# l1_attn: later slots for turning, projecting and normalising the attended rows of the previous batch across TensorE, ScalarE and VectorE

A Trainium2 kernel in raw Bass, reviewed for correctness before it was run.

## The reference

~~~python
import numpy as np
import jax
import jax.numpy as jnp
def _softmax(x, axis=-1):
    return jax.nn.softmax(x, axis=axis)
def _gelu(x):
    return jax.nn.gelu(x, approximate=True)
def _silu(x):
    return jax.nn.silu(x)
def _sigmoid(x):
    return jax.nn.sigmoid(x)
def _layernorm(x, axis=-1, eps=1e-05):
    m = jnp.mean(x, axis=axis, keepdims=True)
    v = jnp.var(x, axis=axis, keepdims=True)
    return (x - m) / jnp.sqrt(v + eps)
def _scatter_add(tgt, idx, src, axis=0):
    return tgt.at[idx].add(src)
def _segment_sum(src, seg, n):
    return jax.ops.segment_sum(src, seg, n)
kernel_name = 'mk_macaron_d2_jaxref_r8_7c55b8'
def setup_inputs(seed: int=0):
    np.random.seed(seed)
    _w = jnp.asarray
    def _L0_attn_setup():
        import jax, jax.numpy as jnp
        import numpy as np
        from jax.lax import associative_scan
        B, S, D, F, G = (4, 512, 128, 512, 32)
        EPS = 1e-06
        def _gate_loop(k, v, q, a):
            kv = (k * v).astype(jnp.complex64)
            def op(e1, e2):
                a1, x1 = e1
                a2, x2 = e2
                return (a1 * a2, a2 * x1 + x2)
            _, h = associative_scan(op, (a, kv), axis=1)
            return q.astype(jnp.complex64) * h
        def _layernorm(x, scale, bias):
            mu = jnp.mean(x, axis=-1, keepdims=True)
            var = jnp.mean(jnp.square(x - mu), axis=-1, keepdims=True)
            return (x - mu) * jax.lax.rsqrt(var + EPS) * scale + bias
        def _groupnorm_complex(y, scale, bias):
            b, s, d = y.shape
            yr = y.reshape(b, s, G, d // G)
            mean = jnp.mean(yr, axis=(1, 3), keepdims=True)
            mean2 = jnp.mean(yr.real ** 2 + yr.imag ** 2, axis=(1, 3), keepdims=True)
            var = mean2 - (mean.real ** 2 + mean.imag ** 2)
            yn = (yr - mean) * jax.lax.rsqrt(var + EPS)
            return yn.reshape(b, s, d) * scale + bias
        key = jax.random.key(seed)
        ks = jax.random.split(key, 16)
        xn = lambda k, shp: jax.random.normal(k, shp, jnp.float32) / np.sqrt(shp[0])
        return {'x': jax.random.normal(ks[0], (B, S, D), jnp.float32), 'Wq': xn(ks[1], (D, D)), 'Wk': xn(ks[2], (D, D)), 'Wv': xn(ks[3], (D, D)), 'Wa': xn(ks[4], (D, 2 * D)), 'Wg': xn(ks[5], (D, D)), 'Wo': xn(ks[6], (D, D)), 'gn_scale': jnp.ones((D,), jnp.float32), 'gn_bias': jnp.zeros((D,), jnp.float32), 'ln1_scale': jnp.ones((D,), jnp.float32), 'ln1_bias': jnp.zeros((D,), jnp.float32), 'W1': xn(ks[7], (D, F)), 'b1': jax.random.normal(ks[8], (F,), jnp.float32) * 1e-06, 'W2': xn(ks[9], (F, D)), 'b2': jax.random.normal(ks[10], (D,), jnp.float32) * 1e-06, 'ln2_scale': jnp.ones((D,), jnp.float32), 'ln2_bias': jnp.zeros((D,), jnp.float32)}
    _L0_attn_in = _L0_attn_setup()
    def _L0_ffn_setup():
        import jax, jax.numpy as jnp
        import numpy as np
        TOPK = 2
        EPS = 1e-06
        key = jax.random.key(seed)
        ks = jax.random.split(key, 8)
        b, t, d, h, n = (2, 128, 128, 256, 16)
        x = jax.random.normal(ks[0], (b, t, d), dtype=jnp.float32)
        router_w = jax.random.normal(ks[1], (n, d), dtype=jnp.float32) * (1.0 / np.sqrt(d))
        router_bias = jnp.zeros((n,), dtype=jnp.float32)
        bank_mag = jax.random.normal(ks[2], (n, d, h), dtype=jnp.float32) * (1.0 / np.sqrt(d))
        bank_freq = jax.random.uniform(ks[3], (n, d, h), dtype=jnp.float32, minval=0.5, maxval=2.0) * (1.0 / np.sqrt(d))
        bank_phase = jax.random.uniform(ks[4], (n, h), dtype=jnp.float32, minval=-0.3, maxval=0.3)
        bank_down = jax.random.normal(ks[5], (n, h, d), dtype=jnp.float32) * (1.0 / np.sqrt(h))
        norm_w = jnp.ones((d,), dtype=jnp.float32)
        return {'x': x, 'router_w': router_w, 'router_bias': router_bias, 'bank_mag': bank_mag, 'bank_freq': bank_freq, 'bank_phase': bank_phase, 'bank_down': bank_down, 'norm_w': norm_w}
    _L0_ffn_in = _L0_ffn_setup()
    def _L1_attn_setup():
        import jax, jax.numpy as jnp
        import numpy as np
        B, T, DIM, H = (2, 256, 128, 16)
        HD = DIM // H
        def _custom_softmax(a):
            a = jnp.clip(a, -100.0, 100.0)
            m = jnp.max(a, axis=-1, keepdims=True)
            e = jnp.exp(a - m)
            p = e / (jnp.sum(e, axis=-1, keepdims=True) + 1e-06)
            p = p + 1e-08
            return p / jnp.sum(p, axis=-1, keepdims=True)
        key = jax.random.key(seed)
        k1, k2, k3 = jax.random.split(key, 3)
        x = jax.random.normal(k1, (B, T, DIM), dtype=jnp.float32)
        w_qkv = jax.random.normal(k2, (3 * DIM, DIM), dtype=jnp.float32) / np.sqrt(DIM)
        w_proj = jax.random.normal(k3, (DIM, DIM), dtype=jnp.float32) / np.sqrt(DIM)
        return {'x': x, 'w_qkv': w_qkv, 'w_proj': w_proj}
    _L1_attn_in = _L1_attn_setup()
    def _L1_ffn_setup():
        import jax, jax.numpy as jnp
        import numpy as np
        E = 8
        K = 2
        R = 64
        ALPHA = 128.0
        SCALING = ALPHA / R
        key = jax.random.key(seed)
        k0, k1, k2, k3 = jax.random.split(key, 4)
        B, S, D = (4, 512, 128)
        x = jax.random.normal(k0, (B, S, D), jnp.float32)
        Wg = jax.random.normal(k1, (E, D), jnp.float32) * 0.02
        bg = jnp.zeros((E,), jnp.float32)
        W1 = jax.random.normal(k2, (E, R, D), jnp.float32) * (1.0 / np.sqrt(D))
        W2 = jax.random.normal(k3, (E, D, R), jnp.float32) * 0.02
        return {'x': x, 'Wg': Wg, 'bg': bg, 'W1': W1, 'W2': W2}
    _L1_ffn_in = _L1_ffn_setup()
    _d = {'L0_attn_x': _L0_attn_in['x'], 'L0_attn_Wq': _L0_attn_in['Wq'], 'L0_attn_Wk': _L0_attn_in['Wk'], 'L0_attn_Wv': _L0_attn_in['Wv'], 'L0_attn_Wa': _L0_attn_in['Wa'], 'L0_attn_Wg': _L0_attn_in['Wg'], 'L0_attn_Wo': _L0_attn_in['Wo'], 'L0_attn_gn_scale': _L0_attn_in['gn_scale'], 'L0_attn_gn_bias': _L0_attn_in['gn_bias'], 'L0_attn_ln1_scale': _L0_attn_in['ln1_scale'], 'L0_attn_ln1_bias': _L0_attn_in['ln1_bias'], 'L0_attn_W1': _L0_attn_in['W1'], 'L0_attn_b1': _L0_attn_in['b1'], 'L0_attn_W2': _L0_attn_in['W2'], 'L0_attn_b2': _L0_attn_in['b2'], 'L0_attn_ln2_scale': _L0_attn_in['ln2_scale'], 'L0_attn_ln2_bias': _L0_attn_in['ln2_bias'], 'L0_ffn_router_w': _L0_ffn_in['router_w'], 'L0_ffn_router_bias': _L0_ffn_in['router_bias'], 'L0_ffn_bank_mag': _L0_ffn_in['bank_mag'], 'L0_ffn_bank_freq': _L0_ffn_in['bank_freq'], 'L0_ffn_bank_phase': _L0_ffn_in['bank_phase'], 'L0_ffn_bank_down': _L0_ffn_in['bank_down'], 'L0_ffn_norm_w': _L0_ffn_in['norm_w'], 'L1_attn_w_qkv': _L1_attn_in['w_qkv'], 'L1_attn_w_proj': _L1_attn_in['w_proj'], 'L1_ffn_Wg': _L1_ffn_in['Wg'], 'L1_ffn_bg': _L1_ffn_in['bg'], 'L1_ffn_W1': _L1_ffn_in['W1'], 'L1_ffn_W2': _L1_ffn_in['W2']}
    _x0 = _d['L0_attn_x']
    _d['L0_attn_x'] = jax.random.normal(jax.random.fold_in(jax.random.key(seed), 1), (32, 256, 128), dtype=_x0.dtype)
    del _x0
    return _d
def reference(L0_attn_x, L0_attn_Wq, L0_attn_Wk, L0_attn_Wv, L0_attn_Wa, L0_attn_Wg, L0_attn_Wo, L0_attn_gn_scale, L0_attn_gn_bias, L0_attn_ln1_scale, L0_attn_ln1_bias, L0_attn_W1, L0_attn_b1, L0_attn_W2, L0_attn_b2, L0_attn_ln2_scale, L0_attn_ln2_bias, L0_ffn_router_w, L0_ffn_router_bias, L0_ffn_bank_mag, L0_ffn_bank_freq, L0_ffn_bank_phase, L0_ffn_bank_down, L0_ffn_norm_w, L1_attn_w_qkv, L1_attn_w_proj, L1_ffn_Wg, L1_ffn_bg, L1_ffn_W1, L1_ffn_W2):
    def _L0_attn_ref(x, Wq, Wk, Wv, Wa, Wg, Wo, gn_scale, gn_bias, ln1_scale, ln1_bias, W1, b1, W2, b2, ln2_scale, ln2_bias):
        import jax, jax.numpy as jnp
        import numpy as np
        from jax.lax import associative_scan
        B, S, D, F, G = (4, 512, 128, 512, 32)
        EPS = 1e-06
        def _gate_loop(k, v, q, a):
            kv = (k * v).astype(jnp.complex64)
            def op(e1, e2):
                a1, x1 = e1
                a2, x2 = e2
                return (a1 * a2, a2 * x1 + x2)
            _, h = associative_scan(op, (a, kv), axis=1)
            return q.astype(jnp.complex64) * h
        def _layernorm(x, scale, bias):
            mu = jnp.mean(x, axis=-1, keepdims=True)
            var = jnp.mean(jnp.square(x - mu), axis=-1, keepdims=True)
            return (x - mu) * jax.lax.rsqrt(var + EPS) * scale + bias
        def _groupnorm_complex(y, scale, bias):
            b, s, d = y.shape
            yr = y.reshape(b, s, G, d // G)
            mean = jnp.mean(yr, axis=(1, 3), keepdims=True)
            mean2 = jnp.mean(yr.real ** 2 + yr.imag ** 2, axis=(1, 3), keepdims=True)
            var = mean2 - (mean.real ** 2 + mean.imag ** 2)
            yn = (yr - mean) * jax.lax.rsqrt(var + EPS)
            return yn.reshape(b, s, d) * scale + bias
        q = x @ Wq
        k = x @ Wk
        v = x @ Wv
        a = x @ Wa
        a_real, a_imag = jnp.split(a, 2, axis=-1)
        a_c = a_real + 1j * a_imag
        mag = jnp.abs(a_c)
        phase = jnp.angle(a_c)
        a_c = jax.nn.sigmoid(mag) * jnp.exp(1j * phase)
        g = (x @ Wg).astype(jnp.complex64)
        y = _gate_loop(k, v, q, a_c)
        y = _groupnorm_complex(y, gn_scale, gn_bias)
        silu_g = g / (1.0 + jnp.exp(-g))
        y = y * silu_g
        y = (y @ Wo.astype(jnp.complex64)).real
        x = _layernorm(x + y, ln1_scale, ln1_bias)
        h = jax.nn.gelu(x @ W1 + b1)
        out = x + (h @ W2 + b2)
        return _layernorm(out, ln2_scale, ln2_bias)
    def _L0_ffn_ref(x, router_w, router_bias, bank_mag, bank_freq, bank_phase, bank_down, norm_w):
        import jax, jax.numpy as jnp
        import numpy as np
        TOPK = 2
        EPS = 1e-06
        b, t, d = x.shape
        scores = jnp.einsum('btd,nd->btn', x, router_w) + router_bias
        topv, topi = jax.lax.top_k(scores, TOPK)
        weights = jax.nn.softmax(topv, axis=-1)
        fx = x.reshape(b * t, d)
        mag = jnp.einsum('td,ndh->tnh', fx, bank_mag)
        freq = jnp.einsum('td,ndh->tnh', fx, bank_freq)
        hidden = jnp.tanh(mag) * jnp.cos(jax.nn.softplus(freq) + 0.1 + bank_phase[None, :, :])
        out_all = jnp.einsum('tnh,nhd->tnd', hidden, bank_down)
        ti = topi.reshape(b * t, TOPK)
        sel = jnp.take_along_axis(out_all, ti[:, :, None], axis=1)
        out = jnp.einsum('tkd,tk->td', sel, weights.reshape(b * t, TOPK)).reshape(b, t, d)
        out = out * jax.lax.rsqrt(jnp.mean(out * out, axis=-1, keepdims=True) + EPS) * norm_w
        return out
    def _L1_attn_ref(x, w_qkv, w_proj):
        import jax, jax.numpy as jnp
        import numpy as np
        B, T, DIM, H = (2, 256, 128, 16)
        HD = DIM // H
        def _custom_softmax(a):
            a = jnp.clip(a, -100.0, 100.0)
            m = jnp.max(a, axis=-1, keepdims=True)
            e = jnp.exp(a - m)
            p = e / (jnp.sum(e, axis=-1, keepdims=True) + 1e-06)
            p = p + 1e-08
            return p / jnp.sum(p, axis=-1, keepdims=True)
        b, t, c = x.shape
        scale = HD ** (-0.5)
        qkv = jnp.einsum('btc,oc->bto', x, w_qkv)
        qkv = qkv.reshape(b, t, 3, H, HD)
        q = jnp.transpose(qkv[:, :, 0], (0, 2, 1, 3))
        k = jnp.transpose(qkv[:, :, 1], (0, 2, 1, 3))
        v = jnp.transpose(qkv[:, :, 2], (0, 2, 1, 3))
        attn = jnp.einsum('bhqd,bhkd->bhqk', q, k) * scale
        causal = jnp.tril(jnp.ones((t, t), dtype=bool))
        attn = jnp.where(causal, attn, -jnp.inf)
        attn = _custom_softmax(attn)
        out = jnp.einsum('bhqk,bhkd->bhqd', attn, v)
        out = jnp.transpose(out, (0, 2, 1, 3)).reshape(b, t, c)
        return jnp.einsum('btc,oc->bto', out, w_proj)
    def _L1_ffn_ref(x, Wg, bg, W1, W2):
        import jax, jax.numpy as jnp
        import numpy as np
        E = 8
        K = 2
        R = 64
        ALPHA = 128.0
        SCALING = ALPHA / R
        orig_shape = x.shape
        D = orig_shape[-1]
        xf = x.reshape(-1, D)
        logits = xf @ Wg.T + bg
        top_gates, top_idx = jax.lax.top_k(logits, K)
        top_gates = jax.nn.softmax(top_gates, axis=-1)
        h = jax.nn.gelu(jnp.einsum('nd,erd->enr', xf, W1), approximate=False)
        eout = SCALING * jnp.einsum('enr,edr->ned', h, W2)
        sel = jnp.take_along_axis(eout, top_idx[:, :, None], axis=1)
        out = jnp.sum(top_gates[:, :, None] * sel, axis=1)
        return out.reshape(orig_shape)
    x = L0_attn_x
    x = x + 0.5 * _L0_ffn_ref(_layernorm(x, axis=-1), L0_ffn_router_w, L0_ffn_router_bias, L0_ffn_bank_mag, L0_ffn_bank_freq, L0_ffn_bank_phase, L0_ffn_bank_down, L0_ffn_norm_w)
    x = x + _L0_attn_ref(_layernorm(x, axis=-1), L0_attn_Wq, L0_attn_Wk, L0_attn_Wv, L0_attn_Wa, L0_attn_Wg, L0_attn_Wo, L0_attn_gn_scale, L0_attn_gn_bias, L0_attn_ln1_scale, L0_attn_ln1_bias, L0_attn_W1, L0_attn_b1, L0_attn_W2, L0_attn_b2, L0_attn_ln2_scale, L0_attn_ln2_bias)
    x = x + 0.5 * _L0_ffn_ref(_layernorm(x, axis=-1), L0_ffn_router_w, L0_ffn_router_bias, L0_ffn_bank_mag, L0_ffn_bank_freq, L0_ffn_bank_phase, L0_ffn_bank_down, L0_ffn_norm_w)
    x = x + 0.5 * _L1_ffn_ref(_layernorm(x, axis=-1), L1_ffn_Wg, L1_ffn_bg, L1_ffn_W1, L1_ffn_W2)
    x = x + _L1_attn_ref(_layernorm(x, axis=-1), L1_attn_w_qkv, L1_attn_w_proj)
    x = x + 0.5 * _L1_ffn_ref(_layernorm(x, axis=-1), L1_ffn_Wg, L1_ffn_bg, L1_ffn_W1, L1_ffn_W2)
    return x
_drawn_inputs = setup_inputs
def setup_inputs(seed=0):
    import zlib
    import numpy as np
    out = dict(_drawn_inputs(seed))
    spreads = {'L0_attn_gn_scale': (1.0, 0.2),
     'L0_attn_gn_bias': (0.0, 0.1),
     'L0_attn_ln1_scale': (1.0, 0.2),
     'L0_attn_ln1_bias': (0.0, 0.1),
     'L0_attn_ln2_scale': (1.0, 0.2),
     'L0_attn_ln2_bias': (0.0, 0.1),
     'L0_ffn_router_bias': (0.0, 0.1),
     'L0_ffn_norm_w': (1.0, 0.2),
     'L1_ffn_bg': (0.0, 0.1)}
    factors = {}
    for name, (base, spread) in spreads.items():
        noise = np.random.default_rng([zlib.crc32(name.encode()), seed]).standard_normal(out[name].shape)
        drawn = base * np.exp(spread * noise) if base else spread * noise
        out[name] = jnp.asarray(drawn.astype(out[name].dtype))
    for name, factor in factors.items():
        out[name] = (out[name] * factor).astype(out[name].dtype)
    return out
~~~

## The kernel before

This version passed the check below.

Parts that the change does not touch are left out, as marked.

~~~python
from contextlib import ExitStack
import concourse.bass as bass
from concourse import mybir
F32 = mybir.dt.float32
BF16 = mybir.dt.bfloat16
I32 = mybir.dt.int32
U32 = mybir.dt.uint32
ALU = mybir.AluOpType
ACT = mybir.ActivationFunctionType
AX = mybir.AxisListType
P = 128
D = 128
B, T = 32, 256
N = B * T
TILES = N // P
GROUP = 4
GW = GROUP * D
GROUPS = TILES // GROUP
LN_EPS = 1e-5
EPS = 1e-6
MAGIC = 1.5 * 2.0 ** 23
PI = 3.141592653589793
TURN = 6.283185
E0, H0 = 16, 256
UNITS = 144
BATCH = 4
NBATCH = UNITS // BATCH
PADDED = UNITS + 2 * BATCH
SLOTS = PADDED * P
DW = D + 1
CLEAR = 8
E1, R1 = 8, 64
ER = E1 * R1
FF = 512
GN_GROUP = 4
HEADS, HD = 16, 8
VW = HD + 1
SEM0 = 120
NEG = -1e30
ALL = ("l0_ffn", "l0_attn", "l0_ffn", "l1_ffn", "l1_attn", "l1_ffn")
def macaron_kernel(nc, a, out, stages=ALL):
# ... lines 42 to 46 left out
    def dram(n, shape, dt=F32):
        return nc.dram_tensor(uniq(n), shape, dt, kind="Internal").ap()
# ... lines 49 to 55 left out
    with ctx:
        def sb(n, shape, dt=F32):
            return ctx.enter_context(nc.sbuf_tensor(uniq(n), shape, dt))
        stage_sems = []
        def semaphore(n):
            stage_sems.append(nc.alloc_semaphore(name=uniq(n), num=SEM0 + len(stage_sems)))
            return stage_sems[-1]
        def gather_semaphore(n):
            return nc.alloc_semaphore(name=uniq(n))
        def end_stage():
            nc.all_engine_barrier(sems_to_clear=range(SEM0, SEM0 + len(stage_sems)))
            for s in stage_sems:
                nc.release_semaphore(s)
            stage_sems.clear()
        X = sb("X", [P, TILES * D])
        XW = sb("XW", [P, TILES * DW])
        XN = XW[:, 0:TILES * D]
# ... lines 73 to 89 left out
        MV = sb("MV", [P, TILES * 2])
# ... lines 91 to 97 left out
        with ExitStack() as st:
            raw = {}
            for n, shape in (("rw", [E0, D]), ("gw", [E1, D]), ("w1", [P, 4, D]), ("w2", [D, ER]),
                             ("qkv", [P, 3, D]), ("proj", [D, D])):
                raw[n] = st.enter_context(nc.sbuf_tensor(uniq("raw_" + n), shape, F32))
            turned = [st.enter_context(nc.psum_tensor(uniq("turned"), [P, 512], F32)) for _ in range(4)]
            s_in = semaphore("s_in")
            s_const = semaphore("s_const")
            s_id = semaphore("s_id")
            s_turn = semaphore("s_turn")
# ... lines 108 to 184 left out
        def norm_stats(src, eps):
            with ExitStack() as st:
                stats = st.enter_context(nc.sbuf_tensor(uniq("stats"), [P, TILES * 6], F32))
                half = st.enter_context(nc.sbuf_tensor(uniq("half"), [P, TILES], F32))
                s_stat = semaphore("s_stat")
                s_var = semaphore("s_var")
                s_std = semaphore("s_std")
# ... lines 192 to 228 left out
        def l0_ffn():
# ... lines 230 to 232 left out
            with ExitStack() as st:
                def sb(n, shape, dt=F32):
                    return st.enter_context(nc.sbuf_tensor(uniq(n), shape, dt))
                def sem(n):
                    return semaphore(n)
                MF = sb("MF", [P, E0 * 2 * H0])
                DN = sb("DN", [P, E0 * 2 * D])
                PH = sb("PH", [P, E0 * H0])
# ... lines 241 to 245 left out
                EBITS = E0.bit_length() - 1
                assert E0 == 1 << EBITS and PADDED % BATCH == 0
                def batch_experts(eng, b):
                    word = eng.value_load(experts_of[0:1, bass.ds(b, 1)], min_val=0, max_val=E0 ** BATCH - 1)
# ... lines 250 to 253 left out
                with ExitStack() as st2:
                    def sb2(n, shape, dt=F32):
                        return st2.enter_context(nc.sbuf_tensor(uniq(n), shape, dt))
                    def sem2(n):
                        return semaphore(n)
                    SC = sb2("SC", [P, TILES * E0])
                    bias_of_all = rbias[:, :].unsqueeze(1).broadcast_to([P, TILES, E0])
                    with ExitStack() as st3:
                        xs = st3.enter_context(nc.sbuf_tensor(uniq("xs"), [P, 2, GW], F32))
                        xsT = st3.enter_context(nc.sbuf_tensor(uniq("xsT"), [P, 2, GW], F32))
                        zero = st3.enter_context(nc.sbuf_tensor(uniq("zero"), [P, CLEAR * DW], F32))
                        pT = [st3.enter_context(nc.psum_tensor(uniq("pT"), [P, 512], F32)) for _ in range(2)]
                        pR = st3.enter_context(nc.psum_tensor(uniq("pR"), [P, TILES * E0], F32))
                        S = {n: semaphore(n) for n in
# ... lines 268 to 334 left out
                    with ExitStack() as st3:
                        def sb3(n, shape, dt=F32):
                            return st3.enter_context(nc.sbuf_tensor(uniq(n), shape, dt))
# ... lines 338 to 349 left out
                        pE = [st3.enter_context(nc.psum_tensor(uniq("pE"), [P, 512], F32)) for _ in range(2)]
                        pS = [st3.enter_context(nc.psum_tensor(uniq("pS"), [P, 512], F32)) for _ in range(2)]
                        S = {n: semaphore(n) for n in ("c", "iota", "delta", "exp", "cnt", "sums")}
# ... lines 353 to 418 left out
                with ExitStack() as st3:
                    s_moved = gather_semaphore("s_moved")
                    s_number = semaphore("s_number")
# ... lines 422 to 434 left out
                with ExitStack() as st3:
                    def sb3(n, shape, dt=F32):
                        return st3.enter_context(nc.sbuf_tensor(uniq(n), shape, dt))
                    BW = BATCH * H0
# ... lines 439 to 448 left out
                    pMag = st3.enter_context(nc.psum_tensor(uniq("pMag"), [P, BW], F32))
                    pFreq = st3.enter_context(nc.psum_tensor(uniq("pFreq"), [P, BW], F32))
                    pT = st3.enter_context(nc.psum_tensor(uniq("pT"), [P, 512], F32))
                    pH = st3.enter_context(nc.psum_tensor(uniq("pH"), [P, BW], F32))
                    pO = st3.enter_context(nc.psum_tensor(uniq("pO"), [P, 512], F32))
                    S = {n: semaphore(n) for n in
                         ("turned", "xgT", "up", "upfreq", "freq", "front", "low", "exp", "ln", "d", "angle", "sin", "hid", "hTp", "hT",
                          "down", "yo", "begun", "none", "ids", "stored", "phase")}
                    S |= {n: gather_semaphore(n) for n in ("in0", "in1", "in2", "in3", "scattered")}
                    block = st3.enter_context(nc.Block())
                    PAIRS = NBATCH // 2
                    LOOPS = (PAIRS - 2) // 2
                    assert NBATCH == 2 * PAIRS and PAIRS == 2 * LOOPS + 2
                    def load(pool, n, slot):
                        pool.dma_start(xg[:, slot, :].rearrange("p (t d) -> p t d", d=DW),
# ... lines 464 to 689 left out
                with ExitStack() as st3:
                    def sb3(n, shape, dt=F32):
                        return st3.enter_context(nc.sbuf_tensor(uniq(n), shape, dt))
                    G = 8
                    R = TILES // G
# ... lines 695 to 699 left out
                    S = {n: semaphore(n) for n in ("g0", "g1", "g2", "second", "mixed", "ms", "rms", "c")}
# ... lines 701 to 750 left out
        def l1_ffn():
            norm_stats(X, LN_EPS)
            XNT = XN
            with ExitStack() as st:
                SC = st.enter_context(nc.sbuf_tensor(uniq("SC"), [P, TILES * E1], F32))
                GA = st.enter_context(nc.sbuf_tensor(uniq("GA"), [P, (TILES + GROUP) * E1], F32))
                bias_of_all = gbias[:, :].unsqueeze(1).broadcast_to([P, TILES, E1])
                with ExitStack() as st3:
                    xs = st3.enter_context(nc.sbuf_tensor(uniq("xs"), [P, 2, GW], F32))
                    xsT = st3.enter_context(nc.sbuf_tensor(uniq("xsT"), [P, 2, GW], F32))
                    pT = [st3.enter_context(nc.psum_tensor(uniq("pT"), [P, 512], F32)) for _ in range(2)]
                    pR = st3.enter_context(nc.psum_tensor(uniq("pR"), [P, TILES * E1], F32))
                    S = {n: semaphore(n) for n in ("xs", "turned", "xsT", "kept", "scores")}
# ... lines 764 to 808 left out
                with ExitStack() as st3:
                    def sb3(n, shape, dt=F32):
                        return st3.enter_context(nc.sbuf_tensor(uniq(n), shape, dt))
# ... lines 812 to 814 left out
                    S = {n: semaphore(n) for n in ("c", "iota", "delta", "exp")}
# ... lines 816 to 840 left out
                with ExitStack() as st3:
                    def sb3(n, shape, dt=F32):
                        return st3.enter_context(nc.sbuf_tensor(uniq(n), shape, dt))
                    CH = ER // P
# ... lines 845 to 847 left out
                    pU, pG, pO = ([st3.enter_context(nc.psum_tensor(uniq(n), [P, 512], F32)) for _ in range(2)] for n in ("pU", "pG", "pO"))
                    S = {n: semaphore(n) for n in ("gates", "up", "gelu", "gated", "out", "taken")}
                    block = st3.enter_context(nc.Block())
                    UN = 2
                    LAG = 2
                    KS = UN * CH
                    @block.tensor
                    def _(pe):
# ... lines 856 to 868 left out
                        def down(i, kk):
# ... lines 870 to 873 left out
                            for j in range(GROUP):
                                last = pe.matmul(pO[g % 2][:, j * D:(j + 1) * D], gated[:, kk % 4, j * P:(j + 1) * P],
                                                 down1T[:, c * P:(c + 1) * P], start=(c == 0 and j == 0),
                                                 stop=(c == CH - 1), skip_group_check=True)
                            last.then_inc(S["out"], 1)
# ... lines 879 to 906 left out
                    def _(dve):
# ... lines 908 to 913 left out
                        def step(i, first):
                            for kk in range(KS):
                                dve.wait_ge(S["gelu"], i * KS + kk + 1)
                                dve.wait_ge(S["out"], i * KS + kk + 1)
                                dve.tensor_tensor(gated[:, kk % 4, :], hid[:, kk % 2, :], pG[kk % 2][:, :], ALU.mult).then_inc(S["gated"], 1)
                                if kk % CH == LAG and not (first and kk < CH):
                                    onto_x(i, kk // CH - 1)
                        step(0, True)
# ... lines 922 to 924 left out
        def l0_attn():
            norm_stats(X, LN_EPS)
            W = 2 * T
            with ExitStack() as st:
                def sb3(n, shape, dt=F32):
                    return st.enter_context(nc.sbuf_tensor(uniq(n), shape, dt))
# ... lines 931 to 939 left out
                with ExitStack() as st3:
                    def t(n, shape=None, dt=F32):
                        return st3.enter_context(nc.sbuf_tensor(uniq(n), shape or [P, W], dt))
# ... lines 943 to 951 left out
                    pT, pq, pk, pv, par, pai, pg, pW = (st3.enter_context(nc.psum_tensor(uniq("p"), [P, 512], F32)) for _ in range(8))
                    S = {n: semaphore(n) for n in
# ... lines 954 to 966 left out
                    HALVES = [slice(h * T, (h + 1) * T) for h in range(2)]
# ... lines 968 to 1109 left out
                    def _(dve):
# ... lines 1111 to 1200 left out
                        LINKS = 16
# ... lines 1202 to 1211 left out
                with ExitStack() as st3:
                    def t(n, shape=None, dt=F32):
                        return st3.enter_context(nc.sbuf_tensor(uniq(n), shape or [P, W], dt))
# ... lines 1215 to 1217 left out
                    pT, pU, pO = ([st3.enter_context(nc.psum_tensor(uniq(n), [P, 512], F32)) for _ in range(2)] for n in ("pT", "pU", "pO"))
                    S = {n: semaphore(n) for n in ("d", "x1", "biased", "turned", "x1T", "up", "gelu", "down", "out")}
                    block = st3.enter_context(nc.Block())
                    over = lambda n: rows[n][:, :].unsqueeze(1).broadcast_to([P, GROUP, D])
                    CHUNKS = FF // P
                    PAIRS = GROUPS // 2
# ... lines 1224 to 1253 left out
                    def _(pe):
# ... lines 1255 to 1266 left out
                        def down(g, u, c):
# ... lines 1268 to 1270 left out
                            for j in range(GROUP):
                                last = pe.matmul(pO[u][:, j * D:(j + 1) * D], hid[:, c, j * P:(j + 1) * P],
                                                 wf2[:, c * D:(c + 1) * D], start=(c == 0 and j == 0), stop=(c == CHUNKS - 1),
                                                 skip_group_check=True)
                            last.then_inc(S["down"], 1)
                        def step(g, u, rest):
                            for c in range(CHUNKS):
                                if c == 0 and rest:
                                    turn(g + 1, 1 - u)
                                if c + 2 < CHUNKS:
# ... lines 1281 to 1313 left out
                with ExitStack() as st3:
                    ys = st3.enter_context(nc.sbuf_tensor(uniq("ys"), [P, 2, GW], F32))
                    S = {n: semaphore(n) for n in ("n", "scaled", "biased", "d")}
# ... lines 1317 to 1329 left out
        def l1_attn():
            norm_stats(X, LN_EPS)
            SCALE = float(HD) ** -0.5
            QT = T // P
            units = [(0, h, 4) for h in range(0, HEADS, 4)] + [(1, h, 2) for h in range(0, HEADS, 2)]
            NU = len(units)
            with ExitStack() as st3:
                def t(n, shape, dt=F32):
                    return st3.enter_context(nc.sbuf_tensor(uniq(n), shape, dt))
                VN = HEADS * VW
                CW = 32
                HG = P // CW
# ... lines 1342 to 1349 left out
                OT = t("OT", [P, QT, 512])
                dif = t("dif", [P, 3, 512])
                ET = t("ET", [P, 4, 512])
                mx = t("mx", [P, 2, 4])
                MC = t("MC", [P, QT, HEADS])
                O = t("O", [P, QT, HEADS, VW])
# ... lines 1356 to 1361 left out
                pS, pX, pOT = ([st3.enter_context(nc.psum_tensor(uniq(n), [P, 512], F32)) for _ in range(2)] for n in ("pS", "pX", "pOT"))
                pA, pB = (st3.enter_context(nc.psum_tensor(uniq(n), [P, 512], F32)) for n in ("pA", "pB"))
                S = {n: semaphore(n) for n in
# ... lines 1365 to 1380 left out
                def _(pe):
# ... lines 1382 to 1397 left out
                        pe.matmul(pB[:, 0:VN], ones[:, :], vrow(0), start=True, stop=False)
                        pe.matmul(pB[:, 0:VN], ones[:, :], vrow(1), start=False, stop=True)
                        pe.matmul(pB[:, VN:2 * VN], ones[:, :], vrow(1), start=True, stop=True).then_inc(S["vsums"], 1)
                    def scores(g, n, par):
                        qt, h0, nh = units[n]
                        K = P * (qt + 1)
                        pe.wait_ge(S["dif"], g + 1)
                        rhs = mask2[:, T - K:T].unsqueeze(1).broadcast_to([P, nh, K])
                        pe.matmul(pS[n % 2][:, :], ident_b[:, :], rhs, start=True, stop=False, skip_group_check=True)
                        for m in range(nh):
                            last = pe.matmul(pS[n % 2][:, m * K:(m + 1) * K], Qm[:, par, h0 + m, qt * P:(qt + 1) * P],
                                             kS[:, par, 0:K], start=False, stop=(m == nh - 1), skip_group_check=True)
                        last.then_inc(S["s"], 1)
                    def turn(g, n):
                        pe.wait_ge(S["dif"], g + 3)
                        pe.wait_ge(S["exp"], g + 1)
                        for m in range(4):
                            last = pe.transpose(pX[n % 2][:, m * P:(m + 1) * P], dif[:, n % 3, m * P:(m + 1) * P], ident[:, :])
                        last.then_inc(S["xp"], 1)
                    def values(g, b, n, par):
                        qt, h0, nh = units[n]
                        pair = qt == 1
                        if pair and n % 2 == 0:
                            return
                        heads = [(n - 1, m) for m in range(nh)] if pair else []
                        heads += [(n, m) for m in range(nh)]
                        pe.wait_ge(S["exp"], g + 3)
                        if n == 0:
                            pe.wait_ge(S["ot0"], b + 1)
                        if n == HEADS // 4 + 1:
                            pe.wait_ge(S["ot1"], b + 1)
                        for kt in range(qt + 1):
                            for u, m in heads:
                                h = units[u][1] + m
                                c0 = CW * (h % HG)
                                last = pe.matmul(pOT[qt][c0:c0 + CW, (h // HG) * P:(h // HG + 1) * P], Vx[:, par, kt, h, :],
                                                 ET[:, u % 4, (m * (qt + 1) + kt) * P:(m * (qt + 1) + kt + 1) * P],
                                                 start=(kt == 0), stop=(kt == qt), tile_position=(0, c0), skip_group_check=True)
                        last.then_inc(S["pv"], 2 if pair else 1)
                    def sums_turned(b, after):
                        pe.wait_ge(S["ot0"], b + 2)
                        if after:
                            pe.wait_ge(S["qkept"], b + 3)
                        else:
                            pe.wait_ge(S["x"], b + 3)
                        for j in range(4):
                            last = pe.transpose(pA[:, j * P:(j + 1) * P], OT[:, 0, j * P:(j + 1) * P], ident[:, :])
                        last.then_inc(S["oturned0"], 1)
                        pe.wait_ge(S["ot1"], b + 2)
                        if after:
                            pe.wait_ge(S["vx"], b + 3)
                        else:
                            pe.wait_ge(S["vkept"], b + 3)
                        for j in range(4):
                            last = pe.transpose(pB[:, j * P:(j + 1) * P], OT[:, 1, j * P:(j + 1) * P], ident[:, :])
                        last.then_inc(S["oturned1"], 1)
                    def attended_turned(b):
                        pe.wait_ge(S["att"], b + 1)
                        for j in range(QT):
                            last = pe.transpose(pA[:, j * P:(j + 1) * P], att[:, j * D:(j + 1) * D], ident[:, :])
                        last.then_inc(S["attT"], 1)
                    def project(b):
                        pe.wait_ge(S["attTs"], b + 1)
                        for j in range(QT):
                            last = pe.matmul(pA[:, T + j * D:T + (j + 1) * D], attT[:, j * P:(j + 1) * P], projT[:, :], start=True, stop=True)
                        last.then_inc(S["out"], 1)
                    def slot(b, par, n, before, after):
                        g = b * NU + n
                        if n == 0:
                            pe.wait_ge(S["q"], b + 1)
                        scores(g, n, par)
                        if before and n == 1:
                            value_sums(b - 1, 1 - par)
                        if after and n == 2:
                            rows_turned(b + 1)
                        if before and n == 6:
                            sums_turned(b - 1, after)
                        if before and n == 9:
                            attended_turned(b - 1)
                        if n >= 2 or before:
                            turn(g - 2, (n - 2) % NU)
                        if n >= 4:
                            values(g - 4, b, n - 4, par)
                        elif before:
                            values(g - 4, b - 1, n - 4 + NU, 1 - par)
                        if after and n == 3:
                            qkv(b + 1)
                        if before and n == 10:
                            project(b - 1)
                    pe.wait_ge(S["c0"], 1)
                    rows_turned(0)
                    qkv(0)
                    pe.wait_ge(S["vx"], 1)
                    for n in range(NU):
                        slot(0, 0, n, False, True)
                    with pe.Fori(0, (B - 2) // 2) as i:
                        for par in (1, 0):
                            for n in range(NU):
                                slot(i * 2 + (2 - par), par, n, True, True)
                    for n in range(NU):
                        slot(B - 1, 1, n, True, False)
                    for n in range(2):
                        turn(B * NU + n - 2, n - 2 + NU)
                        values(B * NU + n - 4, B - 1, n - 4 + NU, 1)
                    for n in range(2, 4):
                        values(B * NU + n - 4, B - 1, n - 4 + NU, 1)
                    value_sums(B - 1, 1)
                    sums_turned(B - 1, False)
                    attended_turned(B - 1)
                    project(B - 1)
                @block.scalar
                def _(act):
                    act.sem_inc(S["exp"], 2)
                    act.sem_inc(S["vkept"], 2)
                    act.sem_inc(S["ot0"], 1)
                    act.sem_inc(S["ot1"], 1)
                    act.preload_act_table_set("exp_and_others")
                    act.wait_ge(S["c0"], 1)
                    def rows_turned(b):
                        act.wait_ge(S["turned"], b + 1)
                        act.activation(xT[:, :], pA[:, 0:T], ACT.Copy).then_inc(S["xT"], 1)
                    def keys(b, par, again=True):
                        act.wait_ge(S["qk"], b + 1)
                        act.activation(kS[:, par, :], pA[:, T:2 * T], ACT.Copy)
                        if again:
                            act.wait_ge(S["q"], b)
                        act.activation(qS[:, :], pA[:, 0:T], ACT.Copy).then_inc(S["qkept"], 1)
                    def queries(b, h0, h1, par):
                        act.wait_ge(S["qkept"], b + 1)
                        for h in range(h0, h1):
                            last = act.activation(Qm[:, par, h, :], qS[:, :], ACT.Copy, scale=hm[:, h:h + 1])
                        if h1 == HEADS:
                            last.then_inc(S["q"], 1)
                    def v_rows(b, par):
                        act.wait_ge(S["v"], b + 1)
                        act.activation(Vx[:, par, :, :, 0:HD], pB[:, 0:2 * D].rearrange("p (k h d) -> p k h d", k=QT, d=HD),
                                       ACT.Copy).then_inc(S["vx"], 1)
                    def keep_sums(b):
                        act.wait_ge(S["vsums"], b + 1)
                        act.activation(Vsum[:, 0:VN], pB[:, 0:VN], ACT.Copy, scale=1e-8)
                        act.activation(Vsum[:, VN:], pB[:, VN:2 * VN], ACT.Copy).then_inc(S["vkept"], 1)
                    def keep_values(b, qt):
                        act.wait_ge(S["pv"], b * NU + 4 + (HEADS // 4 if qt == 0 else NU))
                        act.activation(OT[:, qt, :], pOT[qt][:, :], ACT.Copy).then_inc(S[f"ot{qt}"], 1)
                    def exps(g, n):
                        act.wait_ge(S["xp"], g + 4)
                        act.wait_ge(S["pv"], g + 1)
                        act.activation(ET[:, n % 4, :], pX[n % 2][:, :], ACT.Relu, scale=-1.0).then_inc(S["relu"], 1)
                        act.wait_ge(S["relu"], g + 1)
                        act.activation(ET[:, n % 4, :], ET[:, n % 4, :], ACT.Exp, scale=-1.0).then_inc(S["exp"], 1)
                    def unseen(b, par):
                        act.wait_ge(S["dif"], b * NU + 4 + 2)
                        act.activation(low[:, par, :], MC[:, 0, :], ACT.Exp, scale=-1.0, bias=neg100[:, 0:1]).then_inc(S["low"], 1)
                    def attended_turned(b):
                        act.wait_ge(S["attT"], b + 1)
                        act.activation(attT[:, :], pA[:, 0:T], ACT.Copy).then_inc(S["attTs"], 1)
                    def slot(b, par, n, before, after):
                        g = b * NU + n
                        if n >= 2 or before:
                            exps(g - 2, (n - 2) % NU)
                        if before and n == 2:
                            keep_sums(b - 1)
                        if after and n == 2:
                            rows_turned(b + 1)
                        if after and n == 3:
                            keys(b + 1, 1 - par)
                        if before and n == 4:
                            keep_values(b - 1, 1)
                        if after and n == 4:
                            v_rows(b + 1, 1 - par)
                        if after and n >= 4:
                            queries(b + 1, 2 * (n - 4), 2 * (n - 3), 1 - par)
                        if n == 8:
                            unseen(b, par)
                        if before and n == 9:
                            attended_turned(b - 1)
                        if n == 9:
                            keep_values(b, 0)
                    rows_turned(0)
                    keys(0, 0, again=False)
                    v_rows(0, 0)
                    queries(0, 0, HEADS, 0)
                    for n in range(NU):
                        slot(0, 0, n, False, True)
                    with act.Fori(0, (B - 2) // 2) as i:
                        for par in (1, 0):
                            for n in range(NU):
                                slot(i * 2 + (2 - par), par, n, True, True)
                    for n in range(NU):
                        slot(B - 1, 1, n, True, False)
                    for n in range(2):
                        exps(B * NU + n - 2, n - 2 + NU)
                    keep_values(B - 1, 1)
                    keep_sums(B - 1)
                    attended_turned(B - 1)
                @block.vector
                def _(dve):
                    dve.sem_inc(S["dif"], 2)
                    dve.sem_inc(S["xp"], 3)
                    dve.sem_inc(S["x"], 3)
                    dve.wait_ge(S["c0"], 1)
                    dve.sem_inc(S["pv"], 4)
                    hw = lambda ap: ap.rearrange("p (h w) -> p h w", w=VW)
                    Of = lambda j: O[:, j, :, :].rearrange("p h w -> p (h w)")
                    def norm(b):
                        norm_tiles(dve, lambda j: xs[:, j * D:(j + 1) * D], X, b * (QT * D), b * (2 * QT), QT).then_inc(S["xs"], 1)
                    def unit(g, n, link):
                        qt, h0, nh = units[n]
                        dve.wait_ge(S["s"], g + 1)
                        sc = pS[n % 2][:, :].rearrange("p (h k) -> p h k", h=nh)
                        link(dve.tensor_reduce(mx[:, n % 2, 0:nh], sc, AX.X, ALU.max))
                        link(dve.tensor_scalar(MC[:, qt, h0:h0 + nh], mx[:, n % 2, 0:nh], -100.0, 100.0, ALU.max, ALU.min))
                        dve.wait_ge(S["xp"], g + 1)
                        dve.scalar_tensor_tensor(dif[:, n % 3, :].rearrange("p (h k) -> p h k", h=nh), sc, -100.0,
                                                 MC[:, qt, h0:h0 + nh].unsqueeze(2).broadcast_to([P, nh, P * (qt + 1)]),
                                                 ALU.max, ALU.subtract).then_inc(S["dif"], 1)
                    def finish_sums(b, par, link):
                        ow = lambda p: p[:, :].rearrange("p (h w) -> p h w", w=CW)[:, :, 0:VW]
                        dve.wait_ge(S["low"], b + 1)
                        dve.wait_ge(S["vkept"], b + 3)
                        link(dve.tensor_tensor(O[:, 0, :, :], hw(Vsum[:, VN:]), low[:, par, :].unsqueeze(2).broadcast_to([P, HEADS, VW]), ALU.mult))
                        dve.wait_ge(S["oturned0"], b + 1)
                        dve.tensor_tensor(O[:, 0, :, :], O[:, 0, :, :], ow(pA), ALU.add)
                        dve.wait_ge(S["oturned1"], b + 1)
                        link(dve.tensor_copy(O[:, 1, :, :], ow(pB)))
                    def finish_p(link):
                        link(dve.tensor_scalar(rs[:, :, :], O[:, :, :, HD], 1e-6, None, ALU.add))
                        link(dve.reciprocal(rs[:, :, :], rs[:, :, :]))
                        for j in range(QT):
                            l = dve.tensor_tensor(O[:, j, :, :], O[:, j, :, :], rs[:, j, :].unsqueeze(2).broadcast_to([P, HEADS, VW]), ALU.mult)
                        link(l)
                    def finish(link):
                        for j in range(QT):
                            l = dve.tensor_tensor(Of(j), Of(j), Vsum[:, 0:VN], ALU.add)
                        link(l)
                        link(dve.reciprocal(rs[:, :, :], O[:, :, :, HD]))
                        for j in range(QT):
                            l = dve.tensor_tensor(att[:, j * D:(j + 1) * D].rearrange("p (h d) -> p h d", d=HD), O[:, j, :, 0:HD],
                                                  rs[:, j, :].unsqueeze(2).broadcast_to([P, HEADS, HD]), ALU.mult)
                        l.then_inc(S["att"], 1)
                    def onto_x(b):
                        dve.wait_ge(S["out"], b + 1)
                        xv = X[:, bass.ds(b * (QT * D), QT * D)]
                        dve.tensor_tensor(xv, xv, pA[:, T:2 * T], ALU.add).then_inc(S["x"], 1)
                    def slot(b, par, n, before, after, link):
                        unit(b * NU + n, n, link)
                        if after and n == 0:
                            norm(b + 1)
                        if before and n == 6:
                            finish_sums(b - 1, 1 - par, link)
                        if before and n == 7:
                            finish_p(link)
                        if before and n == 8:
                            finish(link)
                        if before and n == 11:
                            onto_x(b - 1)
                    UNIT_LINKS, END_LINKS = 2 * NU, 7
                    LINKS = UNIT_LINKS + END_LINKS
                    norm(0)
                    link = chain(dve, S["d"])
                    for n in range(NU):
                        slot(0, 0, n, False, True, link)
                    with dve.Fori(0, (B - 2) // 2) as i:
                        link = chain(dve, S["d"], i * (2 * LINKS) + UNIT_LINKS)
                        for par in (1, 0):
                            for n in range(NU):
                                slot(i * 2 + (2 - par), par, n, True, True, link)
                    link = chain(dve, S["d"], (B - 2) * LINKS + UNIT_LINKS)
                    for n in range(NU):
                        slot(B - 1, 1, n, True, False, link)
                    finish_sums(B - 1, 1, link)
                    finish_p(link)
                    finish(link)
                    onto_x(B - 1)
        table = {"l0_ffn": l0_ffn, "l1_ffn": l1_ffn, "l0_attn": l0_attn, "l1_attn": l1_attn}
        end_stage()
        for s in stages:
            table[s]()
            end_stage()
        with ExitStack() as st:
            s_out = semaphore("s_out")
            block = st.enter_context(nc.Block())
            @block.sync
            def _(sp):
                sp.dma_start(out_tiles, X3).then_inc(s_out, 16)
                sp.wait_ge(s_out, 16)
_INS = ['L0_attn_x', 'L0_attn_Wq', 'L0_attn_Wk', 'L0_attn_Wv', 'L0_attn_Wa', 'L0_attn_Wg', 'L0_attn_Wo',
        'L0_attn_gn_scale', 'L0_attn_gn_bias', 'L0_attn_ln1_scale', 'L0_attn_ln1_bias', 'L0_attn_W1',
        'L0_attn_b1', 'L0_attn_W2', 'L0_attn_b2', 'L0_attn_ln2_scale', 'L0_attn_ln2_bias',
        'L0_ffn_router_w', 'L0_ffn_router_bias', 'L0_ffn_bank_mag', 'L0_ffn_bank_freq', 'L0_ffn_bank_phase',
        'L0_ffn_bank_down', 'L0_ffn_norm_w', 'L1_attn_w_qkv', 'L1_attn_w_proj', 'L1_ffn_Wg', 'L1_ffn_bg',
        'L1_ffn_W1', 'L1_ffn_W2']
def kernel(**inputs):
    import numpy as _np
    import concourse.bacc as _bacc
    from concourse import mybir as _mybir
    from concourse.bass_utils import run_bass_kernel_spmd as _run
    nc = _bacc.Bacc("TRN2", target_bir_lowering=False, num_devices=1)
    arrays, args = {}, {}
    for name in _INS:
        v = _np.ascontiguousarray(inputs[name])
        arrays[f"in_{name}_dram"] = v
        args[name] = nc.dram_tensor(f"in_{name}_dram", v.shape, _mybir.dt.from_np(v.dtype), kind="ExternalInput").ap()
    out = nc.dram_tensor("out_0_dram", (B, T, D), _mybir.dt.from_np(_np.dtype("float32")), kind="ExternalOutput").ap()
    macaron_kernel(nc, args, out)
    r = _run(nc, [arrays], core_ids=[0])
    return r.results[0]["out_0_dram"]
~~~

## The change

The attention stage pipelines batches: while the twelve score units of batch b run, the output tail of batch b-1 is threaded between them. The change spreads that tail over more slots so that no engine waits long on another. VectorE's final row scaling becomes `finish_rows` in slot 9. TensorE turns the attended rows at the end of slot 10 and projects them in slot 11, and ScalarE copies the turned rows out in slot 11. The arithmetic and the number of semaphore increments per batch stay the same.

~~~diff
--- before.py
+++ after.py
@@ -1471,10 +1471,10 @@
                         if after and n == 2:
                             rows_turned(b + 1)
                         if before and n == 6:
                             sums_turned(b - 1, after)
-                        if before and n == 9:
-                            attended_turned(b - 1)
+                        if before and n == 11:
+                            project(b - 1)
                         if n >= 2 or before:
                             turn(g - 2, (n - 2) % NU)
                         if n >= 4:
                             values(g - 4, b, n - 4, par)
@@ -1482,9 +1482,9 @@
                             values(g - 4, b - 1, n - 4 + NU, 1 - par)
                         if after and n == 3:
                             qkv(b + 1)
                         if before and n == 10:
-                            project(b - 1)
+                            attended_turned(b - 1)
                     pe.wait_ge(S["c0"], 1)
                     rows_turned(0)
                     qkv(0)
                     pe.wait_ge(S["vx"], 1)
@@ -1568,12 +1568,12 @@
                         if after and n >= 4:
                             queries(b + 1, 2 * (n - 4), 2 * (n - 3), 1 - par)
                         if n == 8:
                             unseen(b, par)
-                        if before and n == 9:
-                            attended_turned(b - 1)
                         if n == 9:
                             keep_values(b, 0)
+                        if before and n == 11:
+                            attended_turned(b - 1)
                     rows_turned(0)
                     keys(0, 0, again=False)
                     v_rows(0, 0)
                     queries(0, 0, HEADS, 0)
@@ -1630,8 +1630,9 @@
                         for j in range(QT):
                             l = dve.tensor_tensor(Of(j), Of(j), Vsum[:, 0:VN], ALU.add)
                         link(l)
                         link(dve.reciprocal(rs[:, :, :], O[:, :, :, HD]))
+                    def finish_rows():
                         for j in range(QT):
                             l = dve.tensor_tensor(att[:, j * D:(j + 1) * D].rearrange("p (h d) -> p h d", d=HD), O[:, j, :, 0:HD],
                                                   rs[:, j, :].unsqueeze(2).broadcast_to([P, HEADS, HD]), ALU.mult)
                         l.then_inc(S["att"], 1)
@@ -1648,8 +1649,10 @@
                         if before and n == 7:
                             finish_p(link)
                         if before and n == 8:
                             finish(link)
+                        if before and n == 9:
+                            finish_rows()
                         if before and n == 11:
                             onto_x(b - 1)
                     UNIT_LINKS, END_LINKS = 2 * NU, 7
                     LINKS = UNIT_LINKS + END_LINKS
@@ -1667,8 +1670,9 @@
                         slot(B - 1, 1, n, True, False, link)
                     finish_sums(B - 1, 1, link)
                     finish_p(link)
                     finish(link)
+                    finish_rows()
                     onto_x(B - 1)
         table = {"l0_ffn": l0_ffn, "l1_ffn": l1_ffn, "l0_attn": l0_attn, "l1_attn": l1_attn}
         end_stage()
         for s in stages:
~~~

## The check

The check is the build for the chip, then a run in the instruction-level simulator with its race detector on. The run must end, and the outputs must be finite and agree with the reference within bounds. The ways it can end:

A. it passes
B. a data race: two accesses to the same memory (SBUF, PSUM or DRAM) that nothing orders, a PSUM bank conflict among them
C. a semaphore race: a wait that different increments can meet, or an increment or clear that is not ordered with a wait and can change what the wait sees
D. deadlock or hang: instructions wait on each other for ever, whether the build finds the cycle, the simulator stops, or the run times out
E. NaN or inf turns up in an output or on the way
F. wrong values: finite, but they differ from the reference by more than the check allows
G. a read of memory that was never written or still holds another tile's data, or an access out of bounds
H. the build refuses the kernel: no space, an operand or instruction that the hardware rules do not allow, or a check of the builder such as low-precision accumulation
I. the chip stops the program with an error

## The review, before the run

Only the order of instructions within l1_attn's three compute streams changes, so the main risk is a cross-engine cycle, followed by reuse of `pA`.

**Semaphore `xp`, PE to ACT and DVE.** VectorE seeds it with `dve.sem_inc(S["xp"], 3)`, and each `turn` adds 1. After `turn(k)` it stands at k+4. `exps(k)` waits with `act.wait_ge(S["xp"], g + 4)`, so it needs `turn(k)` itself. VectorE's `dve.wait_ge(S["xp"], g + 1)` in `unit` needs only `turn(g-3)`, which agrees with the seed and the three `dif` slots.

**Slot 11, first trip with `before` true (b=1, g=23).**
- PE issues `scores(23, 11)`, then the moved `project(0)`, and only then `turn(21, 9)`. `project(0)` starts with `pe.wait_ge(S["attTs"], b + 1)`, so it needs `attTs` >= 1.
- ACT opens the slot with `exps(21, 9)`, which waits for `xp` >= 25. Its `attended_turned(0)`, the only producer of `attTs`, now stands at the end of that slot.
- Before PE's slot 11 the last turn is `turn(20)`, issued in slot 10, so `xp` = 24.

PE therefore needs `attTs`, which ACT raises only after `exps(21)`. That needs `turn(21)`, which stands behind `project(0)` in PE's own stream. `xp` stays at 24 against 25 and `attTs` at 0 against 1.

Nothing else shown increments either semaphore, and the `xp` thresholds leave no spare count. The Trainium skill's page "TensorE: Matmul & The Clock Gate" keeps matmuls in program order, so `turn(21)`, made of transposes, cannot pass the blocked projection. VectorE gets through `unit(23)`, since `xp` = 24 meets g+1 = 24, and then stops in `onto_x(0)` waiting for `out`.

The old order had no cycle. ACT copied in slot 9 after `exps(g-2)`, and PE's `turn` of slot 9 waited on nothing from that copy. `project` came at the end of slot 10, after that slot's `turn`. In the new code, placing `project` after `turn` and `values`, or ACT's copy ahead of `exps`, would break this cycle.

**Earlier slots of b=1.** PE's `attended_turned(0)` at the end of slot 10 waits for `att` >= 1, which `finish_rows` in DVE's slot 9 gives. DVE's `unit` in slot 9 needs only earlier turns and scores. The trip therefore reaches slot 11.

**`pA`.** `sums_turned` writes it, and VectorE reads it in `finish_sums`. PE overwrites columns 0:T only after `att`, which comes later in VectorE's stream. `project` writes T:2T only after `attTs`, which follows ACT's read. `onto_x` reads after `out`. No two engines meet in the bank before the stop.

**`att`, `rs`, `O`.** `finish` still ends with `link(dve.reciprocal(rs...))`, so `finish_rows` reads a linked result. The intervening `unit` touches `mx`, `MC` and `dif`, not these tensors. The rows moved out of `finish` carried no link, so `END_LINKS` = 7 remains right.

**`Vsum`.** Its last readers are in `finish` in slot 8, and `keep_sums` overwrites it in slot 2 of the next batch. `att` follows those reads, so the ordering through PE remains.

**`OT`, `pOT`.** `keep_values(b, 0)` now precedes ACT's copy in the tail; its waits are unchanged.

**Epilogue.** `finish_rows()` is called before `onto_x(B - 1)`, and the PE and ACT tails match it.

**Shapes, dtypes, space and numerics** are unchanged, with no new tile or operand.

The place that deserves the least trust is `project(b - 1)` placed ahead of `turn(g - 2, ...)` in PE's slot 11, against ACT's copy placed behind `exps` in the same slot.

Chances: A 2%, B 1%, C 1%, D 94%, E 0.5%, F 0.5%, G 0.5%, H 0.5%, I 0%.

Forecast: D.

## The result

The version deadlocked.

~~~text
DeadlockException: Deadlock detected!
simulate(): machine quiescent with 13 timeline(s) still parked — deadlock:
  core 0 I-12248: parked on DeviceAcquire { device: Engine { engine: PE, component: WAIT_STAGE }, role: OTHER, parts: DeviceParts { mask: 65535, mode: 0 } }
  core 0 I-12248: parked on SemWait { wait: SyncWait { sync_type: semaphore, id: 149, ant_name: Some("attTs_513"), wait_mode: sem_ge_reg, wait_value: None, wait_reg: Some("PE_tmp_12016") }, receive_overhead_ns: 29 }
  core 0 I-12249: parked on DeviceAcquire { device: Engine { engine: PE, component: WAIT_STAGE }, role: OTHER, parts: DeviceParts { mask: 65535, mode: 0 } }
  core 0 I-12251: parked on DeviceAcquire { device: Engine { engine: PE, component: WAIT_STAGE }, role: OTHER, parts: DeviceParts { mask: 65535, mode: 0 } }
  core 0 I-13033: parked on SemWait { wait: SyncWait { sync_type: semaphore, id: 141, ant_name: Some("xp_505"), wait_mode: sem_ge_reg, wait_value: None, wait_reg: Some("Activation_tmp_13030") }, receive_overhead_ns: 4 }
  core 0 I-14010: parked on SemWait { wait: SyncWait { sync_type: semaphore, id: 97, ant_name: Some("barrier_Pool_Activation_PE_DVE_SP_release"), wait_mode: sem_ge_imm, wait_value: Some(1), wait_reg: None }, receive_overhead_ns: 0 }
  core 0 I-14012: parked on SemWait { wait: SyncWait { sync_type: semaphore, id: 96, ant_name: Some("barrier_Pool_Activation_PE_DVE_SP_gather"), wait_mode: sem_ge_imm, wait_value: Some(4), wait_reg: None }, receive_overhead_ns: 8 }
  core 0 I-15742: parked on SemWait { wait: SyncWait { sync_type: semaphore, id: 150, ant_name: Some("out_514"), wait_mode: sem_ge_reg, wait_value: None, wait_reg: Some("DVE_tmp_13371") }, receive_overhead_ns: 11 }
  Core 0: PE waits for ACT, ACT waits for PE.
  The program has branches, so an instruction said to be still to come may never run.
  Core 0: PE is stuck at I-12248 (Matmult, kernel.py:1462): attTs_513 (Sem149) is 0 and must be >= 1. ACT I-13041 (Activation, kernel.py:1553) would add 1, but comes 5 instructions after I-13033, where ACT is stuck; 3 more instructions would add to it.
  Core 0: ACT is stuck at I-13033 (EventSemaphore, just before kernel.py:1545): xp_505 (Sem141) is 24 and must be >= 25. PE I-12035 (Matmult, kernel.py:1415) adds 1 on each pass of its loop, and PE is stuck in that loop at I-12248; 37 more instructions would add to it.
[cut]
~~~

## The repair

A later version passed the same check. Against the failing version:

~~~diff
--- before.py
+++ after.py
@@ -1565,19 +1565,19 @@
                             keep_values(b - 1, 1)
                         if after and n == 4:
                             v_rows(b + 1, 1 - par)
                         if after and n >= 4:
                             queries(b + 1, 2 * (n - 4), 2 * (n - 3), 1 - par)
                         if n == 8:
                             unseen(b, par)
                         if n == 9:
                             keep_values(b, 0)
-                        if before and n == 11:
+                        if before and n == 10:
                             attended_turned(b - 1)
                     rows_turned(0)
                     keys(0, 0, again=False)
                     v_rows(0, 0)
                     queries(0, 0, HEADS, 0)
                     for n in range(NU):
                         slot(0, 0, n, False, True)
                     with act.Fori(0, (B - 2) // 2) as i:
                         for par in (1, 0):
~~~

## Why

The cause is the order of two calls in slot 11, each legal within its own stream.

**TensorE, slot 11.** After `scores`, the changed code runs `if before and n == 11:` / `project(b - 1)`. Only after that comes `turn(g - 2, (n - 2) % NU)`. `project` begins with `pe.wait_ge(S["attTs"], b + 1)`.

**ScalarE, slot 11.** The slot opens with `exps(g - 2, (n - 2) % NU)`, which begins with `act.wait_ge(S["xp"], g + 4)`. The moved `attended_turned(b - 1)`, whose copy raises `attTs`, stands at the end of the slot.

The waiter and the holder in code order are therefore as follows. On TensorE, the wait for `attTs` stands before the transposes that raise `xp`. On ScalarE, the wait for `xp` stands before the copy that raises `attTs`. Each engine waits for something the other has only later in its own stream.

**The numbers.** `before` is first true for b = 1, the first `par` pass of the first `Fori` trip. With `NU` = 12, slot 11 has g = 23.
- `project(0)` needs `attTs` >= 1. No batch has raised it yet, so it is 0.
- `exps(21)` needs `xp` >= 25. VectorE seeds 3 and each `turn` adds 1, so the last turn issued, `turn(20)`, leaves 24.

The tool prints exactly these values: `attTs_513 (Sem149) is 0 and must be >= 1` and `xp_505 (Sem141) is 24 and must be >= 25`. It adds that the `attTs` increment "comes 5 instructions after I-13033, where ACT is stuck", and it sums up: "PE waits for ACT, ACT waits for PE." A third wait, on `out_514` with a DVE register, fits VectorE in `onto_x(0)`. It is a consequence, because `project(0)` is the producer of `out`.

**The repair.** One line changes: ScalarE's `if before and n == 11:` becomes `if before and n == 10:`. The copy now stands at the end of slot 10, just ahead of slot 11's `exps(21)`.

In the new place the copy waits for `attT` >= 1. TensorE raises this at the end of its slot 10, after `turn(20)`. Before the copy, ScalarE's slot 10 runs `exps(20)`, which needs `xp` >= 24, and `turn(20)` gives that. TensorE's `attended_turned(0)` needs `att`, which VectorE's slot 9 gives. So `attTs` reaches 1 without `turn(21)`, `project(0)` runs, and `turn(21)` then releases `exps(21)`.

This cures the fault. The cycle is gone, no wait was dropped or weakened, and the repaired version passed the same check.

**Lines that the repair leaves alone.** The split of `finish` into `finish_rows`, its call in VectorE's slot 9, its call in the epilogue, and TensorE's `attended_turned` at the end of slot 10 all remain in the passing version. The early `project` in TensorE's slot 11 also remains. It is half of the cycle, and it became harmless once ScalarE's half moved.

**What is not settled.** Placing `project` after `turn` and `values` in TensorE's slot 11 would by the same counting also break the cycle; that is not run. The printed tool text is cut and does not show VectorE's threshold for `out`. Nothing shows whether the new schedule is faster.

## On a chip

By the code, the kernel would hang on a chip too, since the two waits can never be met whatever the timing; no chip run is shown. The Trainium skill's "Debugging Trainium Hangs" lists an unsatisfiable set of semaphore waits among the kernel-level causes of a hang. TensorE's reorder window offers no way out, since it pulls only weight loads ahead and keeps matmuls in order.

## The review in hindsight

The review was right in letter, place and numbers. The deciding step was to write out slot 11 of the first batch with `before` true in each engine's code order and to put values on the semaphores: "`xp` stays at 24 against 25 and `attTs` at 0 against 1." The tool printed the same four numbers.

It also compared the old order and saw why that had no cycle: `project` came after slot 10's `turn`, and ScalarE's copy came a slot earlier. Of the two cures it named, "ACT's copy ahead of `exps`" is in effect the one that passed, since the end of ScalarE's slot 10 directly precedes slot 11's `exps`. The other, moving `project` after `turn` and `values`, was not run.

It foresaw VectorE's stop in `onto_x(0)`, which the parked wait on `out_514` bears out. No real flaw shows.

## What to carry to other kernels

When calls move between slots of a pipeline written as separate engine streams, lay out the affected slot for each engine in code order and mark every wait and increment. Look for a pair where each engine's wait stands before the increment the other needs. Equal increment totals do not help here: by the code every batch still raises `attTs` once, but too late in its stream. Do this with numbers for the first trip on which the moved branch is taken, and count any seeds given to the semaphores.
